# A change to a kernel

A Trainium2 kernel in raw Bass. Each change is traced through the code before it is run; then its result is given, and at the end why.

## The inputs

From the reference program:

~~~python
kernel_name = 'mk_sandwich_d1_jaxref_r8_3e604d'
~~~

The reference program's inputs, by name, type and shape:

~~~text
L0_attn_x: float32 [16, 512, 128]
L0_attn_Wr: float32 [128, 128]
L0_attn_Wk: float32 [128, 128]
L0_attn_Wv: float32 [128, 128]
L0_attn_Wo: float32 [128, 128]
L0_attn_r_mu: float32 [128]
L0_attn_k_mu: float32 [128]
L0_attn_v_mu: float32 [128]
L0_attn_w: float32 [128]
L0_attn_u: float32 [128]
L0_ffn_gate_W: float32 [8, 128]
L0_ffn_w1_e: float32 [8, 128, 512]
L0_ffn_w3_e: float32 [8, 128, 512]
L0_ffn_w2_e: float32 [8, 512, 128]
L0_ffn_w1_s: float32 [8, 128, 64]
L0_ffn_w3_s: float32 [8, 128, 64]
L0_ffn_w2_s: float32 [8, 64, 128]
~~~

## The kernel

This version passes the check below. Parts that the changes do not touch are left out, as marked.

~~~python
from contextlib import ExitStack
import concourse.bass as bass
from concourse import mybir
F32 = mybir.dt.float32
F32R = mybir.dt.float32r
BF16 = mybir.dt.bfloat16
I32 = mybir.dt.int32
ALU = mybir.AluOpType
ACT = mybir.ActivationFunctionType
AX_X = mybir.AxisListType.X
P = 128
EPS = 1e-5
LOWEST = -3.0e38
CONSTS = 21
def wait(eng, sem, value):
    if isinstance(value, int) and value <= 0:
        return
    eng.wait_ge(sem, value)
class Own:
    def __init__(self, eng, sem, per, step, passed=None):
        self.eng, self.sem, self.per, self.base, self.n, self.passed = eng, sem, per, step * per, 0, passed
    def did(self, ins):
        self.n += 1
        ins.then_inc(self.sem, 1)
    def settle(self):
        self.eng.wait_ge(self.sem, self.base + self.n)
        if self.passed is not None:
            self.eng.sem_inc(self.passed, 1)
    def end(self):
        assert self.n == self.per, (self.n, self.per)
def pipeline(eng, count, skew, step, turn=2, new_turn=lambda: None):
    first, last = skew + skew % 2 + 2, count - count % 2
    last -= (last - first) % turn
    for t in range(first):
        step(t, t % turn, t // turn)
    with eng.Fori(0, (last - first) // turn) as i:
        new_turn()
        for n in range(first, first + turn):
            step(turn * i + n, n % turn, i + n // turn)
    new_turn()
    for t in range(last, count + skew):
        step(t, t % turn, t // turn)
def within(t, count):
    return not isinstance(t, int) or 0 <= t < count
def wait_turns(eng, sems, amount, n, at):
    if isinstance(n, int):
        wait(eng, sems[at], amount * (n // len(sems)))
    else:
        eng.wait_ge(sems[at], amount // len(sems) * (n - at))
def build(nc, x_d, Wr_d, Wk_d, Wv_d, Wo_d, rmu_d, kmu_d, vmu_d, w_d, u_d,
          gate_d, w1_d, w3_d, w2_d, w1s_d, w3s_d, w2s_d, out_d):
    NB, T, D = x_d.shape
    E, _, F = w1_d.shape
    NS, _, FS = w1s_d.shape
    J = T // P
    C = F // P
    SEL = 2
    TOK = NB * T
    GROUPS = [(0, 1), (1, 4)] + [(b, b + 4) for b in range(4, NB, 4)]
    SPLITS = 2 * E + 2
    assert D == P and NS * FS == F and NB % 2 == 0 and T == F == 512
    REGION = TOK + P
    SLOTS = SEL * TOK // P + E
    ROWS = E * REGION + E * P
    XW = D + 2
    NOWHERE = float(4 * TOK)
    x_t = x_d.rearrange("b (j p) d -> b p j d", p=P)
    out_t = out_d.rearrange("b (j p) d -> b p j d", p=P)
    xs_d = nc.dram_tensor("xs_rows", [ROWS, XW], F32, kind="Internal").ap()
    ys_d = nc.dram_tensor("ys_rows", [SEL * TOK, D], F32, kind="Internal").ap()
    ys_t = ys_d.rearrange("(b j p k) d -> b p j (k d)", p=P, j=J, k=SEL)
    xfT_d = nc.dram_tensor("xfT_batches", [NB * P, T], F32, kind="Internal").ap()
    with ExitStack() as ctx:
        def sb(name, shape, dt=F32):
            return ctx.enter_context(nc.sbuf_tensor(name, shape, dt))
        def sem(name):
            return ctx.enter_context(nc.semaphore(name))
        def sem2(name):
            return [sem(name + "_even"), sem(name + "_odd")]
        bank = [ctx.enter_context(nc.psum_tensor(f"bank{n}", [P, 512], F32)) for n in range(8)]
        w13h = sb("w13h", [P, E, 2, F], F32R)
# ... lines 82 to 151 left out
        pickedg = sb("pickedg", [P, SEL * J, E])
        gsum = sb("gsum", [P, SEL, J])
        zsum = sb("zsum", [P, J])
        zinv = sb("zinv", [P, J])
        nextrow_i = sb("nextrow_i", [P, E], I32)
        region0 = sb("region0", [P, E])
        tcount = sb("tcount", [P, E])
        tedge = sb("tedge", [P, E, TOK // P])
        tnum = sb("tnum", [P, E])
        tend = sb("tend", [P, E])
        tjump = sb("tjump", [P, E])
        one8 = sb("one8", [P, E])
        slotno = sb("slotno", [P, SLOTS])
        edge0 = sb("edge0", [P, TOK // P])
        past = sb("past", [P, E, SLOTS])
        pastj = sb("pastj", [P, E, SLOTS])
        slot_n = sb("slot_n", [P, SLOTS])
        slot_r = sb("slot_r", [P, SLOTS])
        slot_e = sb("slot_e", [P, SLOTS])
        slot_ne = sb("slot_ne", [P, SLOTS])
        slot_ei = sb("slot_ei", [P, SLOTS], I32)
        slot_row = sb("slot_row", [P, SLOTS], I32)
        xs = sb("xs", [P, 4, XW])
        xsTh = sb("xsTh", [P, 2, P], F32R)
        xsTl = sb("xsTl", [P, 2, P], F32R)
        sg = xT[:, 0, 0:F]
        h = ek
        hT = th
        ys = sb("ys", [P, 2, D])
        yrow = sb("yrow", [P, 4], I32)
        fxT = xfT
        fxTh, fxTl = w13h[:, 0, :, :], w13l[:, 0, :, :]
        fsg = ek
        fh = enk
        y2 = w2[:, 0:4, :, :].rearrange("p (q n) c d -> p q (n c d)", q=2).rearrange("p q (j n) -> p q j n", j=J)
        acc, acc2, fn = xn, ekcnt[:, :, :].rearrange("p q (j d) -> p q j d", d=D), xT[:, 0, 0:J * D].rearrange("p (j d) -> p j d", d=D)
        res = y
        consts, consts0 = sem("consts"), sem("consts0")
        w_small, w_big = sem("w_small"), sem("w_big")
        turned, setup_act, setup_dve = sem("turned"), sem("setup_act"), sem("setup_dve")
        x_in, w13_in = [sem(f"x_in{n}") for n in range(len(GROUPS))], [sem(f"w13_in{n}") for n in range(5)]
        xfT_out, scattered, residual_done = sem2("xfT_out"), sem2("scattered"), sem("residual_done")
        hi_ready, lo_ready = sem("hi_ready"), sem("lo_ready")
        ln1_stats, ln1_rstd = sem("ln1_stats"), sem("ln1_rstd")
        ln3_stats, ln3_rstd = sem("ln3_stats"), sem("ln3_rstd")
        ln2_stats, ln2_rstd = sem("ln2_stats"), sem("ln2_rstd")
        xn_ready, xT_psum, xT_ready = sem("xn_ready"), sem("xT_psum"), sem("xT_ready")
        rk_psum, v_psum, exps_ready = sem("rk_psum"), sem("v_psum"), sem("exps_ready")
        ekcnt_ready, y_ready, attn_psum, an_ready = sem("ekcnt_ready"), sem("y_ready"), sem("attn_psum"), sem("an_ready")
        xf_ready, xfT_psum, xfT_ready = sem("xf_ready"), sem("xfT_psum"), sem("xfT_ready")
        logits_psum, ldiff_ready, expl_ready = sem("logits_psum"), sem("ldiff_ready"), sem("expl_ready")
        both_ready, rank_psum, idx_ready = sem("both_ready"), sem("rank_psum"), sem("idx_ready")
        pads_ready, table_ready = sem("pads_ready"), sem("table_ready")
        padded, padded_unused = sem("padded"), sem("padded_unused")
        xs_in, ys_out = [sem(f"xs_in{n}") for n in range(4)], sem2("ys_out")
        xsT_psum, xsTh_ready, xsT_ready = sem("xsT_psum"), sem("xsTh_ready"), sem("xsT_ready")
        g_psum, u_psum, silu_ready, h_ready = sem("g_psum"), sem("u_psum"), sem("silu_ready"), sem("h_ready")
        hT_psum, hT_ready, y_psum, ys_ready = sem("hT_psum"), sem("hT_ready"), sem("y_psum"), sem("ys_ready")
        yrow_ready = sem("yrow_ready")
        f_in, y2_in, out_done = sem2("f_in"), sem2("y2_in"), sem2("out_done")
        fxTh_ready, fxT_ready = sem("fxTh_ready"), sem("fxT_ready")
        fgu_psum, fsilu, fh_ready = sem("fgu_psum"), sem("fsilu"), sem("fh_ready")
        down_done, shared_used = sem("down_done"), sem("shared_used")
        fstats, frstd, fn_ready, res_ready = sem("fstats"), sem("frstd"), sem("fn_ready"), sem("res_ready")
        own = {k: sem("own_" + k) for k in ("stats1", "ln3", "mix", "ln2", "route", "place", "table", "pool1", "pool3", "pool2",
                                            "acc", "fln", "poolf")}
        act_passed, pool_passed, dve_passed = sem("act_passed"), sem("pool_passed"), sem("dve_passed")
        block = ctx.enter_context(nc.Block())
        ps_xT, ps_xfT, ps_r, ps_k, ps_attn, ps_small = (bank[n] for n in (0, 1, 2, 3, 6, 7))
        ps_v = (bank[4], bank[5])
        ps_logits = ps_small[:, 0:J * E]
        ps_rank = ps_small[:, J * E:2 * J * E]
        ps_total = ps_small[:, 2 * J * E:2 * J * E + E]
        ps_xsT, ps_g, ps_u, ps_hT, ps_y = (bank[n] for n in (0, 1, 2, 3, 4))
        ps_fg, ps_fu, ps_sh = bank[0:2], bank[2:4], bank[4:6]
        def xcols(b):
            v = x_all[:, b, :] if isinstance(b, int) else x_all[:, bass.ds(b, 1), :].rearrange("p a n -> p (a n)")
            return v.rearrange("p (j d) -> p j d", d=D)
        def weight(n):
            half = E // 2
            raw_w = stage[:, n // half % 2, n % half, :]
            if n >= 2 * E:
                return sh_h[:, n - 2 * E, :], sh_l[:, n - 2 * E, :], raw_w
            return w13h[:, n % E, n // E, :], w13l[:, n % E, n // E, :], raw_w
        def first_groups(t):
            return {0: [1], 1: [2, 3], 2: [4]}.get(t, []) if isinstance(t, int) else []
        def splits(t):
            return {1: range(0, E), 2: range(E, 2 * E), 3: range(2 * E, SPLITS)}.get(t, ()) if isinstance(t, int) else ()
        def group_of(b):
            return sum(b >= end for _, end in GROUPS)
        @block.sync
        def _(sp):
            for n, wd in enumerate((Wr_d, Wk_d, Wv_d, Wo_d)):
                sp.dma_start(raw[:, n, :], wd).then_inc(w_small, 16)
            sp.dma_start(xcols(0), x_t[0]).then_inc(x_in[0], 16)
            sp.dma_start(gate_raw[:, :], gate_d).then_inc(w_small, 16)
            for n, vd in enumerate((rmu_d, kmu_d, vmu_d)):
                sp.dma_start(mu[:, n:n + 1], vd.rearrange("(d a) -> d a", a=1)).then_inc(w_small, 16)
            sp.dma_start(wvec[:, :], w_d.rearrange("(d a) -> d a", a=1)).then_inc(w_small, 16)
            sp.dma_start(uvec[:, :], u_d.rearrange("(d a) -> d a", a=1)).then_inc(w_small, 16)
            def load_x(g):
                for b in range(*GROUPS[g]):
                    sp.dma_start(xcols(b), x_t[b]).then_inc(x_in[g], 16)
            def load_w13(n):
                wait(sp, lo_ready, E // 2 * (n - 1))
                if n == 4:
                    for k, wd in enumerate((w1s_d, w3s_d)):
                        sp.dma_start(stage[:, n % 2, k, :].rearrange("p (n f) -> p n f", f=FS), wd.rearrange("n d f -> d n f"))\
                          .then_inc(w13_in[n], 16)
                else:
                    some = slice(n % 2 * (E // 2), (n % 2 + 1) * (E // 2))
                    sp.dma_start(stage[:, n % 2, :, :], (w3_d if n // 2 else w1_d)[some].rearrange("e d f -> d e f"))\
                      .then_inc(w13_in[n], 16)
            for load, n in ((load_x, 1), (load_w13, 0), (load_w13, 1), (load_x, 2), (load_x, 3),
                            (load_w13, 2), (load_x, 4), (load_w13, 3), (load_w13, 4)):
                load(n)
            sp.wait_ge(lo_ready, SPLITS)
            sp.dma_start(w2[:, :, :, :], w2_d.rearrange("e (c f) d -> f e c d", f=P)).then_inc(w_big, 16)
            sp.dma_start(w2s[:, :, :], w2s_d.rearrange("n f d -> (n f) d").rearrange("(c f) d -> f c d", f=P))\
              .then_inc(w_big, 16)
            def mix(t, par, half):
                c = t - 5
                if within(c, NB):
                    sp.wait_ge(xfT_ready, c + 1)
                    sp.dma_start(xfT_d[c * P:(c + 1) * P, :] if isinstance(c, int) else xfT_d[bass.ds(c * P, P), :],
                                 xfT[:, 1 - par, :]).then_inc(xfT_out[1 - par], 16)
            pipeline(sp, NB, 5, mix)
            sp.wait_ge(pads_ready, 1)
            for e in range(E):
                row = sp.value_load(nextrow_i[0:1, e:e + 1], min_val=0, max_val=E * REGION - P)
                sp.dma_start(xs_d[bass.ds(row, P), :], zrow[:, :]).then_inc(padded, 16)
            sp.wait_ge(table_ready, 1)
            for q in range(2):
                sp.wait_ge(scattered[q], NB // 2 * SEL * J * 16)
            sp.wait_ge(padded, E * 16)
            sp.wait_ge(padded_unused, 16)
            def load_slot(k, at, turn):
                if within(k, SLOTS):
                    wait(sp, xsT_psum, k - 3)
                    wait(sp, yrow_ready, k - 3)
                    row = sp.value_load(slot_row[0:1, k:k + 1] if isinstance(k, int) else slot_row[0:1, bass.ds(k, 1)],
                                        min_val=0, max_val=ROWS - P)
                    sp.dma_start(xs[:, at, :], xs_d[bass.ds(row, P), :]).then_inc(xs_in[at], 16)
            pipeline(sp, SLOTS, 4, load_slot, turn=4)
            for q in range(2):
                sp.wait_ge(xfT_out[q], NB // 2 * 16)
            def carry(n, par, half):
                if within(n, NB):
                    wait(sp, fxT_ready, n - 1)
                    sp.dma_start(fxT[:, par, :], xfT_d[n * P:(n + 1) * P, :] if isinstance(n, int)
                                 else xfT_d[bass.ds(n * P, P), :]).then_inc(f_in[par], 16)
                if isinstance(n, int) and n == 1:
                    for q in range(2):
                        sp.wait_ge(ys_out[q], SLOTS // 2 * 16)
                b = n - 1
                if within(b, NB):
                    wait(sp, shared_used, b - 1)
                    src = ys_t[b] if isinstance(b, int) else ys_t[bass.ds(b, 1)].rearrange("a p j d -> p (a j) d")
                    sp.dma_start(y2[:, 1 - par, :, :], src).then_inc(y2_in[1 - par], 16)
                o = n - 4
                if within(o, NB):
                    sp.wait_ge(res_ready, o + 1)
                    dst = out_t[o] if isinstance(o, int) else out_t[bass.ds(o, 1)].rearrange("a p j d -> p (a j) d")
                    sp.dma_start(dst, res[:, par, :].rearrange("p (j d) -> p j d", d=D)).then_inc(out_done[par], 16)
            pipeline(sp, NB, 4, carry)
            for q in range(2):
                sp.wait_ge(out_done[q], NB // 2 * 16)
        @block.gpsimd
        def _(pool):
            g = nc.gpsimd
            g.memset(ident[:, :], 0.0).then_inc(consts0, 1)
            g.memset(upper[:, :], 0.0).then_inc(consts0, 1)
            n = 0
            def const(ins):
                nonlocal n
                n += 1
                ins.then_inc(consts, 1)
            def numbers(out, pattern, base=0, per_partition=0):
                const(g.iota(out, pattern=pattern, base=base, channel_multiplier=per_partition,
                             allow_small_or_imprecise_dtypes=True))
            for tile, value in ((ones[:, :], 1.0), (zrow[:, 0:D], 0.0), (zrow[:, D:D + 1], NOWHERE),
                                (zrow[:, D + 1:XW], 0.0), (mhalf[:, :], -0.5), (one8[:, :], 1.0),
                                (xT[:, 0, 0:2], 0.0), (xT[:, 1, 0:2], 0.0), (Aprev[:, 0:2], 0.0), (Bprev[:, 0:2], 0.0),
                                (cnt[:, 0:1], 0.0)):
                const(g.memset(tile, value))
            numbers(first[:, :, :], [[0, J], [-1, E]], base=E)
            numbers(cnt[:, 1:T], [[1, T - 1]])
            numbers(nextrow[:, :], [[REGION, E]])
            numbers(region0[:, :], [[REGION, E]])
            numbers(slotno[:, :], [[1, SLOTS]])
            numbers(edge0[:, :], [[P, TOK // P]])
            for q in range(2):
                numbers(xf[:, q, :, D], [[2 * P, J]], base=2 * T * (q - 2), per_partition=2)
            pool.wait_ge(consts0, 2)
            const(g.affine_select(out=ident[:, :], in_=ident[:, :], compare_op=ALU.not_equal, fill=1.0, base=0,
                                  pattern=[[-1, P]], channel_multiplier=1))
            const(g.affine_select(out=upper[:, :], in_=upper[:, :], compare_op=ALU.is_ge, fill=1.0, base=0,
                                  pattern=[[-1, P]], channel_multiplier=1))
            assert n == CONSTS
            pool.wait_ge(consts, CONSTS)
            pool.dma_start(xs_d[E * REGION:ROWS, :].rearrange("(a p) d -> p a d", p=P),
                           zrow[:, :].rearrange("p (a d) -> p a d", a=1).to_broadcast([P, E, XW])).then_inc(padded_unused, 16)
            def rsqrt(me, stats_sem, count, ve, nm, rs, nb, done, width):
                pool.wait_ge(stats_sem, count)
                pool.sem_inc(pool_passed, 1)
                me.did(g.tensor_tensor(rs, ve, mhalf[:, 0:width], ALU.pow))
                me.settle()
                g.tensor_tensor(nb, nm, rs, ALU.mult).then_inc(done, 1)
                me.end()
            def rsqrt1(g):
                tiles = slice(GROUPS[g][0] * J, GROUPS[g][1] * J)
                rsqrt(Own(pool, own["pool1"], 1, g, pool_passed), ln1_stats, g + 1,
                      veps1[:, tiles], nmean1[:, tiles], rstd1[:, tiles], nbias1[:, tiles], ln1_rstd,
                      tiles.stop - tiles.start)
            rsqrt1(0)
            def step(t, par, half):
                m, b, r, c, d = t - 2, t - 3, t - 4, t - 5, t - 6
                def scatter(k, q):
                    for j in range(J):
                        pool.indirect_dma_start(
                            xs_d[:, :], bass.IndirectOffsetOnAxis(ap=idx[:, q, k * J + j:k * J + j + 1], axis=0),
                            xf[:, q, j, :], None).then_inc(scattered[q], 16)
                if within(d, NB):
                    scatter(1, par)
                if within(r, NB):
                    rsqrt(Own(pool, own["pool3"], 1, r, pool_passed), ln3_stats, r + 1,
                          veps3[:, par, :], nmean3[:, par, :], rstd3[:, par, :], nbias3[:, par, :], ln3_rstd, J)
                if within(b, NB):
                    rsqrt(Own(pool, own["pool2"], 1, b, pool_passed), ln2_stats, b + 1,
                          veps2[:, :], nmean2[:, :], rstd2[:, :], nbias2[:, :], ln2_rstd, J)
                for group in first_groups(t):
                    rsqrt1(group)
                if within(m, NB):
                    pool.wait_ge(exps_ready, m + 1)
                    pool.sem_inc(pool_passed, 1)
                    wait(pool, y_ready, m - 1)
                    pool.sem_inc(pool_passed, 1)
                    g.tensor_tensor(ekcnt[:, par, :], ek[:, par, :], cnt[:, :], ALU.mult).then_inc(ekcnt_ready, 1)
                if within(c, NB):
                    pool.wait_ge(idx_ready, c + 1)
                    pool.sem_inc(pool_passed, 1)
                    scatter(0, 1 - par)
            pipeline(pool, NB, 6, step)
            def spread(k, at, turn):
                pool.wait_ge(ys_ready, k + 1)
                pool.sem_inc(pool_passed, 1)
                pool.indirect_dma_start(ys_d[:, :], bass.IndirectOffsetOnAxis(ap=yrow[:, at:at + 1], axis=0),
                                        ys[:, at % 2, :], None, bounds_check=SEL * TOK - 1, oob_is_err=False)\
                    .then_inc(ys_out[at % 2], 16)
            pipeline(pool, SLOTS, 0, spread, turn=4)
            def last_norm(b, par, half):
                if within(b, NB):
                    rsqrt(Own(pool, own["poolf"], 1, b, pool_passed), fstats, b + 1,
                          veps2[:, :], nmean2[:, :], rstd2[:, :], nbias2[:, :], frstd, J)
            pipeline(pool, NB, 0, last_norm)
        @block.scalar
        def _(act):
            s = nc.scalar
            act.wait_ge(w_small, 160)
            s.activation(eu[:, :], uvec[:, :], ACT.Exp).then_inc(setup_act, 1)
            act.wait_ge(setup_dve, 2)
            s.activation(decay[:, :], wfull[:, :], ACT.Exp, scale=-1.0).then_inc(setup_act, 1)
            s.activation(grow[:, :], wfull[:, :], ACT.Exp).then_inc(setup_act, 1)
            act.wait_ge(consts, CONSTS)
            def tiles_of(small, b):
                return small[:, b * J:(b + 1) * J] if isinstance(b, int) else small[:, bass.ds(b * J, J)]
            def norm(dst, src, rs, nb):
                for j in range(J):
                    last = s.activation(dst(j), src[:, j, :], ACT.Identity, bias=nb[:, j:j + 1], scale=rs[:, j:j + 1])
                return last
            def step(t, par, half):
                a, m, b, r, c = t - 1, t - 2, t - 3, t - 4, t - 5
                q = 1 - par
                if within(c, NB):
                    wait(act, logits_psum, c - 1)
                    wait_turns(act, xfT_out, 16, c, q)
                    act.wait_ge(xfT_psum, c + 1)
                    s.activation(xfT[:, q, :], ps_xfT[:, :], ACT.Copy).then_inc(xfT_ready, 1)
                if within(m, NB):
                    act.wait_ge(rk_psum, m + 1)
                    wait(act, y_ready, m - 1)
                    wait(act, ekcnt_ready, m - 1)
                    s.activation(th[:, par, :], ps_r[:, :], ACT.Tanh, scale=0.5)
                    s.activation(enk[:, par, :], ps_k[:, :], ACT.Exp, scale=-1.0)
                    s.activation(ek[:, par, :], ps_k[:, :], ACT.Exp).then_inc(exps_ready, 1)
                if within(c, NB):
                    act.wait_ge(ldiff_ready, c + 1)
                    s.activation(expl[:, q, :], ldiff[:, :, :].rearrange("p j e -> p (j e)"), ACT.Exp)\
                     .then_inc(expl_ready, 1)
                if within(a, NB):
                    act.wait_ge(ln1_rstd, group_of(a) + 1 if isinstance(a, int) else len(GROUPS))
                    wait(act, xT_psum, a)
                    act.sem_inc(act_passed, 1)
                    norm(lambda j: xn[:, j, :], xcols(a), tiles_of(rstd1, a), tiles_of(nbias1, a)).then_inc(xn_ready, 1)
                    wait(act, v_psum, a - 1)
                    act.wait_ge(xT_psum, a + 1)
                    s.activation(xT[:, q, 2:T + 2], ps_xT[:, :], ACT.Copy).then_inc(xT_ready, 1)
                for n in splits(t):
                    if n % (E // 2) == 0:
                        act.wait_ge(w13_in[n // (E // 2)], 32 if n == 2 * E else 16)
                        act.sem_inc(act_passed, 1)
                    hi, _, raw_w = weight(n)
                    s.activation(hi, raw_w, ACT.Copy).then_inc(hi_ready, 1)
                if within(r, NB):
                    wait_turns(act, scattered, SEL * J * 16, r, par)
                    act.wait_ge(ln3_rstd, r + 1)
                    act.sem_inc(act_passed, 1)
                    norm(lambda j: xf[:, par, j, 0:D], xcols(r), rstd3[:, par, :], nbias3[:, par, :])\
                        .then_inc(xf_ready, 1)
                if within(b, NB):
                    wait(act, residual_done, b)
                    act.wait_ge(ln2_rstd, b + 1)
                    norm(lambda j: an[:, j, :], ps_attn[:, :].rearrange("p (j d) -> p j d", d=D), rstd2, nbias2)\
                        .then_inc(an_ready, 1)
            pipeline(act, NB, 5, step)
            act.wait_ge(y_ready, NB)
            act.wait_ge(v_psum, NB)
            def tile(k, par, half):
                if within(k - 4, SLOTS):
                    act.wait_ge(yrow_ready, k - 3)
                    wait_turns(act, ys_out, 16, k - 4, par)
                    act.wait_ge(y_psum, k - 3)
                    s.activation(ys[:, par, :], ps_y[:, 0:D], ACT.Copy).then_inc(ys_ready, 1)
                if within(k - 3, SLOTS):
# ... lines 476 to 488 left out
            act.wait_ge(hT_psum, SLOTS)
            def shared(t, par, half):
                m, r = t - 1, t - 3
                def silu(c):
                    if within(m, NB):
                        act.wait_ge(fgu_psum, C * m + (c + 1))
                        wait(act, fh_ready, C * m + (c - 1))
                        s.activation(fsg[:, c % 2, :], ps_fg[c % 2][:, :], ACT.Silu).then_inc(fsilu, 1)
                def part(js):
                    if within(r, NB):
                        for j in js:
                            last = s.activation(fn[:, j, :], acc2[:, 1 - par, j, :], ACT.Identity,
                                                bias=nbias2[:, j:j + 1], scale=rstd2[:, j:j + 1])
                        return last
                silu(0)
                if within(r, NB):
# ... lines 505 to 512 left out
                if within(t, NB):
                    act.wait_ge(f_in[par], 16 * half + 16)
                    wait(act, fgu_psum, C * (t - 1))
                    s.activation(fxTh[:, par, :], fxT[:, par, :], ACT.Copy).then_inc(fxTh_ready, 1)
# ... lines 517 to 519 left out
        def _(pe):
# ... lines 521 to 526 left out
            pe.wait_ge(setup_dve, 11)
            def step(t, par, half):
                a, m, b, c = t - 1, t - 2, t - 3, t - 5
                def project(n, dst):
                    p.matmul(dst[:, :], mix_w[:, n, 0, :], xT[:, par, 2:T + 2], start=True, stop=False)
                    return p.matmul(dst[:, :], mix_w[:, n, 1, :], xT[:, par, 1:T + 1], start=False, stop=True)
                if within(m, NB):
                    pe.wait_ge(xT_ready, m + 1)
# ... lines 535 to 575 left out
            def split(dst, left, right, last_stop=True):
                (lh, ll), (rh, rl) = left, right
                p.matmul(dst, ll, rh, start=True, stop=False)
                p.matmul(dst, lh, rl, start=False, stop=False)
                return p.matmul(dst, lh, rh, start=False, stop=True)
            pe.wait_ge(w_big, 32)
            pe.wait_ge(lo_ready, 2 * E)
            pe.wait_ge(table_ready, 1)
            def expert(k):
                return pe.value_load(slot_ei[0:1, k:k + 1] if isinstance(k, int) else slot_ei[0:1, bass.ds(k, 1)],
                                     min_val=0, max_val=E - 1)
            known = []
            def tile(k, at, turn):
                q = 1 - at % 2
                def up(dst, n):
                    wh, wl = (w[:, bass.ds(known[-1], 1), n, :].rearrange("p a f -> p (a f)") for w in (w13h, w13l))
                    return split(dst[:, :], (xsTh[:, q, :], xsTl[:, q, :]), (wh, wl))
                known.append(expert(k - 1) if within(k - 1, SLOTS) else None)
                if within(k - 3, SLOTS):
                    wait(pe, h_ready, k - 2)
# ... lines 596 to 598 left out
                if within(k - 1, SLOTS):
                    if isinstance(k, int) and k == 1:
                        pe.wait_ge(xsT_ready, 1)
                    else:
                        pe.wait_ge(h_ready, k - 1)
                    up(ps_g, 0).then_inc(g_psum, 1)
# ... lines 605 to 609 left out
                if within(k - 3, SLOTS):
                    e3 = known[-3] if len(known) >= 3 else expert(k - 3)
                    pe.wait_ge(hT_ready, k - 2)
                    for c in range(C):
# ... lines 614 to 619 left out
            pe.wait_ge(ys_ready, SLOTS)
            def shared(m, par, half):
                def up(c):
                    wait(pe, fh_ready, C * m + (c - 1))
                    x = (fxTh[:, par, :], fxTl[:, par, :])
                    for n, dst in enumerate((ps_fg, ps_fu)):
                        last = split(dst[c % 2][:, :], (sh_h[:, n, c * P:(c + 1) * P], sh_l[:, n, c * P:(c + 1) * P]), x)
                    last.then_inc(fgu_psum, 1)
                def down(b, q, c):
                    pe.wait_ge(fh_ready, C * b + (c + 1))
                    if c == 0:
                        wait(pe, shared_used, b - 1)
                    for j in range(J):
                        last = p.matmul(ps_sh[q][:, j * P:(j + 1) * P], fh[:, c % 2, j * P:(j + 1) * P], w2s[:, c, :],
                                        start=(c == 0 and j == 0), stop=(c == C - 1), skip_group_check=True)
                    last.then_inc(down_done, 1)
# ... lines 636 to 646 left out
        def _(dve):
            v = nc.vector
            stats1 = Own(dve, own["stats1"], NB * J + len(GROUPS), 0)
            def first_stats(g):
                start, stop = GROUPS[g]
                dve.wait_ge(x_in[g], 16 * (stop - start))
                dve.sem_inc(dve_passed, 1)
                for b in range(start, stop):
                    for j in range(J):
                        stats1.did(v.bn_stats(st1[:, (b - start) * J + j, :], xcols(b)[:, j, :]))
                stats1.settle()
                dve.sem_inc(dve_passed, 1)
                for n in range((stop - start) * J):
                    last = v.bn_aggr(mv1[:, start * J + n, :], st1[:, n, :])
                stats1.did(last)
                stats1.settle()
                tiles = slice(start * J, stop * J)
                v.tensor_scalar(veps1[:, tiles], mv1[:, tiles, 1], EPS, None, ALU.add)
                v.tensor_scalar(nmean1[:, tiles], mv1[:, tiles, 0], -1.0, None, ALU.mult).then_inc(ln1_stats, 1)
# ... lines 666 to 681 left out
            def over(small):
                return small.rearrange("p (j a) -> p j a", a=1).to_broadcast([P, J, E])
            def step(t, par, half):
                m, b, r, c = t - 2, t - 3, t - 4, t - 5
# ... lines 686 to 697 left out
                best = xf[:, cp, :, D + 1]
                def low(n):
                    hi, lo, raw_w = weight(n)
                    dve.wait_ge(hi_ready, n + 1)
                    v.tensor_tensor(lo, raw_w, hi.bitcast(F32), ALU.subtract).then_inc(lo_ready, 1)
                def m_ekv():
                    dve.wait_ge(v_psum, m + 1)
                    mix_next.did(v.tensor_tensor(ekv[:, :], ps_v[par][:, :], ek[:, par, :], ALU.mult))
                def m_bprev():
                    dve.wait_ge(exps_ready, m + 1)
                    mix_next.did(v.tensor_tensor_scan(Bprev[:, 2:T], grow[:, 1:T - 1], enk[:, par, 1:T - 1], 0.0,
                                                      ALU.mult, ALU.add))
                def m_vb():
                    mix.settle()
                    mix.did(v.tensor_tensor(vb[:, :], ekv[:, :], Bprev[:, :], ALU.mult))
                def m_aprev():
                    mix.did(v.tensor_tensor_scan(Aprev[:, 2:T], decay[:, 1:T - 1], ekv[:, 1:T - 1], 0.0,
                                                 ALU.mult, ALU.add))
                def m_cnt():
                    mix.settle()
                    dve.wait_ge(ekcnt_ready, b + 1)
                    mix.did(v.tensor_tensor(vb[:, :], vb[:, :], ekcnt[:, bp, :], ALU.add))
                def m_wkv():
                    mix.settle()
                    mix.did(v.scalar_tensor_tensor(out=vb[:, :], in0=vb[:, :], scalar=eu[:, 0:1], in1=Aprev[:, :],
                                                   op0=ALU.mult, op1=ALU.add))
                def m_y():
                    mix.settle()
                    mix.end()
                    wait(dve, attn_psum, b - 1)
                    v.scalar_tensor_tensor(out=y[:, bp, :], in0=th[:, bp, :], scalar=1.0, in1=vb[:, :],
                                           op0=ALU.add, op1=ALU.mult).then_inc(y_ready, 1)
                def l_stats(j):
                    if j == 0:
                        dve.wait_ge(attn_psum, b + 1)
                        dve.sem_inc(dve_passed, 1)
                    ln2.did(v.bn_stats(st2[:, j, :], ps_attn[:, j * P:(j + 1) * P]))
                def l_aggr():
                    ln2.settle()
                    dve.sem_inc(dve_passed, 1)
                    for j in range(J):
                        last = v.bn_aggr(mv2[:, j, :], st2[:, j, :])
                    ln2.did(last)
                def l_done():
                    ln2.settle()
                    ln2.end()
                    wait(dve, an_ready, b)
                    v.tensor_scalar(veps2[:, :], mv2[:, :, 1], EPS, None, ALU.add)
                    v.tensor_scalar(nmean2[:, :], mv2[:, :, 0], -1.0, None, ALU.mult).then_inc(ln2_stats, 1)
                def r_max():
                    dve.wait_ge(logits_psum, c + 1)
                    route.did(v.tensor_reduce(lmax[:, :], logits, AX_X, ALU.max))
                def r_diff():
                    route.settle()
                    wait(dve, expl_ready, c)
                    v.tensor_tensor(ldiff[:, :, :], logits, over(lmax[:, :]), ALU.subtract).then_inc(ldiff_ready, 1)
                def r_cand():
                    dve.wait_ge(ldiff_ready, c + 1)
                    route.did(v.scalar_tensor_tensor(out=cand[:, :, :], in0=ldiff[:, :, :], scalar=0.0,
                                                     in1=first[:, :, :], op0=ALU.is_equal, op1=ALU.mult))
                def r_best():
                    route.settle()
                    wait_turns(dve, scattered, SEL * J * 16, c, cp)
                    route.did(v.tensor_reduce(best, cand[:, :, :], AX_X, ALU.max))
                def r_one():
                    route.settle()
                    route.did(v.tensor_tensor(one, cand[:, :, :], over(best), ALU.is_equal))
                def r_rest():
                    route.settle()
                    route.did(v.scalar_tensor_tensor(out=rest[:, :, :], in0=one, scalar=LOWEST, in1=ldiff[:, :, :],
                                                     op0=ALU.mult, op1=ALU.add))
                def r_rmax():
                    route.settle()
                    route.did(v.tensor_reduce(rmax[:, :], rest[:, :, :], AX_X, ALU.max))
                def r_cand2():
                    route.settle()
                    route.did(v.tensor_tensor(cand2[:, :, :], rest[:, :, :], over(rmax[:, :]), ALU.is_equal))
                def r_cand3():
                    route.settle()
                    route.did(v.tensor_tensor(cand3[:, :, :], cand2[:, :, :], first[:, :, :], ALU.mult))
                def r_best2():
                    route.settle()
                    route.did(v.tensor_reduce(cbest2[:, :], cand3[:, :, :], AX_X, ALU.max))
                def r_two():
                    route.settle()
                    route.did(v.tensor_tensor(two, cand3[:, :, :], over(cbest2[:, :]), ALU.is_equal))
                def r_both():
                    route.settle()
                    route.end()
                    v.tensor_tensor(both[:, :], chosen[:, 0, :], chosen[:, 1, :], ALU.add).then_inc(both_ready, 1)
                def twice(x):
                    return x.rearrange("p (a n) -> p a n", a=1).to_broadcast([P, SEL, J * E])
                def p_gates():
                    dve.wait_ge(expl_ready, c + 1)
                    place.did(v.tensor_tensor(pickedg[:, :, :].rearrange("p (k j) e -> p k (j e)", k=SEL), chosen[:, :, :],
                                              twice(expl[:, cp, :]), ALU.mult))
                    place.did(v.tensor_reduce(zsum[:, :], expl[:, cp, :].rearrange("p (j e) -> p j e", e=E), AX_X, ALU.add))
                    place.did(v.tensor_scalar(xf[:, cp, :, D], xf[:, cp, :, D], float(2 * 2 * T), None, ALU.add))
                def p_sums():
                    place.settle()
                    place.did(v.tensor_reduce(gsum[:, :, :].rearrange("p k j -> p (k j)"), pickedg[:, :, :], AX_X, ALU.add))
                    place.did(v.reciprocal(zinv[:, :], zsum[:, :]))
                def p_rank():
                    dve.wait_ge(rank_psum, c + 1)
                    place.did(v.tensor_tensor(rank[:, :, :], ps_rank.rearrange("p (j e) -> p j e", e=E),
                                              nextrow[:, :].rearrange("p (a e) -> p a e", a=1).to_broadcast([P, J, E]),
                                              ALU.add))
                def p_gates2():
                    place.settle()
                    place.did(v.tensor_tensor(nextrow[:, :], ps_total, nextrow[:, :], ALU.add))
                    eight = slice(c * 8, c * 8 + 8) if isinstance(c, int) else bass.ds(c * 8, 8)
                    place.did(v.scalar_tensor_tensor(
                        out=gates_all[:, eight].rearrange("p (k j) -> p k j", k=SEL), in0=gsum[:, :, :], scalar=0.5,
                        in1=zinv[:, :].rearrange("p (a j) -> p a j", a=1).to_broadcast([P, SEL, J]),
                        op0=ALU.mult, op1=ALU.mult))
                def p_pick():
                    place.did(v.tensor_tensor(picked[:, :, :].rearrange("p (k j) e -> p k (j e)", k=SEL), chosen[:, :, :],
                                              twice(rank[:, :, :].rearrange("p j e -> p (j e)")), ALU.mult))
                def p_rows():
                    place.settle()
                    place.did(v.tensor_reduce(posf[:, :], picked[:, :, :], AX_X, ALU.add))
                    place.settle()
                    place.end()
                    v.tensor_copy(idx[:, cp, :], posf[:, :]).then_inc(idx_ready, 1)
                def residual():
                    dve.wait_ge(an_ready, r + 1)
                    rsd.did(v.tensor_tensor(xcols(r), an[:, :, :], xcols(r), ALU.add))
                    rsd.settle()
                    rsd.end()
                def third_stats():
                    dve.sem_inc(dve_passed, 1)
                    for j in range(J):
                        ln3.did(v.bn_stats(st3[:, j, :], xcols(r)[:, j, :]))
                def third_aggr():
                    ln3.settle()
                    dve.sem_inc(dve_passed, 1)
                    wait(dve, xf_ready, r - 1)
                    dve.sem_inc(dve_passed, 1)
                    for j in range(J):
                        last = v.bn_aggr(mv3[:, rp, j, :], st3[:, j, :])
                    ln3.did(last)
                    ln3.settle()
                    ln3.end()
                    v.tensor_scalar(veps3[:, rp, :], mv3[:, rp, :, 1], EPS, None, ALU.add)
                    v.tensor_scalar(nmean3[:, rp, :], mv3[:, rp, :, 0], -1.0, None, ALU.mult).then_inc(ln3_stats, 1)
                def run(has, *parts):
                    if has:
                        for part in parts:
                            part() if callable(part) else part[0](*part[1:])
                run(has_b, m_vb, m_aprev, m_cnt, m_wkv, m_y)
                run(has_r, residual, third_stats, third_aggr)
                for n in splits(t):
                    low(n)
                for j in range(J):
                    run(has_b, (l_stats, j))
                run(has_c, r_max)
                run(has_b, l_aggr)
                run(has_c, r_diff)
                run(has_b, l_done)
                run(has_c, r_cand)
                run(has_m, m_bprev)
                run(has_c, r_best, r_one, r_rest)
                run(has_m, m_ekv)
                run(has_c, r_rmax, r_cand2, r_cand3, r_best2, r_two, r_both, p_gates, p_sums, p_rank, p_gates2, p_pick,
                    p_rows)
                for g in first_groups(t):
                    first_stats(g)
            pipeline(dve, NB, 5, step)
            dc = Own(dve, own["table"], 12, 0)
            def do(ins):
                dc.did(ins)
                dc.settle()
            dve.wait_ge(own["place"], NB * 10)
            v.tensor_copy(nextrow_i[:, :], nextrow[:, :]).then_inc(pads_ready, 1)
            dve.wait_ge(w_big, 32)
            dc.did(v.tensor_scalar(w2s[:, :, :], w2s[:, :, :], 0.5 / NS, None, ALU.mult))
            do(v.tensor_tensor(tcount[:, :], nextrow[:, :], region0[:, :], ALU.subtract))
            do(v.tensor_tensor(tedge[:, :, :],
                               tcount[:, :].rearrange("p (e a) -> p e a", a=1).to_broadcast([P, E, TOK // P]),
                               edge0[:, :].rearrange("p (a n) -> p a n", a=1).to_broadcast([P, E, TOK // P]), ALU.is_gt))
            do(v.tensor_reduce(tnum[:, :], tedge[:, :, :], AX_X, ALU.add))
            dc.did(v.tensor_tensor_scan(tend[:, :], one8[:, :], tnum[:, :], 0.0, ALU.mult, ALU.add))
            do(v.tensor_scalar(tjump[:, :], tnum[:, :], -float(P), float(REGION), ALU.mult, ALU.add))
            slots = slotno[:, :].rearrange("p (a n) -> p a n", a=1).to_broadcast([P, E, SLOTS])
            do(v.tensor_tensor(past[:, :, :], slots,
                               tend[:, :].rearrange("p (e a) -> p e a", a=1).to_broadcast([P, E, SLOTS]), ALU.is_ge))
            dc.did(v.tensor_reduce(slot_n[:, :], past[:, :, :].rearrange("p e n -> p n e"), AX_X, ALU.add))
            do(v.tensor_tensor(pastj[:, :, :], past[:, :, :],
                               tjump[:, :].rearrange("p (e a) -> p e a", a=1).to_broadcast([P, E, SLOTS]), ALU.mult))
            dc.did(v.tensor_reduce(slot_r[:, :], pastj[:, :, :].rearrange("p e n -> p n e"), AX_X, ALU.add))
            do(v.tensor_scalar(slot_e[:, :], slot_n[:, :], float(E - 1), None, ALU.min))
            do(v.tensor_scalar(slot_ne[:, :], slot_e[:, :], -1.0, float(E), ALU.mult, ALU.add))
            dc.end()
            v.tensor_copy(slot_ei[:, :], slot_e[:, :])
            v.scalar_tensor_tensor(out=slot_row[:, :], in0=slotno[:, :], scalar=float(P), in1=slot_r[:, :],
                                   op0=ALU.mult, op1=ALU.add).then_inc(table_ready, 1)
            def tile(k, at, turn):
                par = at % 2
                if within(k, SLOTS):
                    dve.wait_ge(xsTh_ready, k + 1)
                    v.tensor_tensor(xsTl[:, par, :], ps_xsT[:, 0:P], xsTh[:, par, :].bitcast(F32), ALU.subtract)\
                     .then_inc(xsT_ready, 1)
                if within(k - 1, SLOTS):
                    wait(dve, hT_psum, k - 2)
                    dve.wait_ge(silu_ready, k)
                    dve.wait_ge(u_psum, k)
                    v.tensor_tensor(h[:, 1 - par, :], ps_u[:, :], sg, ALU.mult).then_inc(h_ready, 1)
                if within(k, SLOTS):
                    dve.wait_ge(xs_in[at], 16 * turn + 16)
                    if not isinstance(k, int) or k >= 4:
                        wait_turns(dve, ys_out, 16, k - 2, par)
                    ne = slot_ne[:, k:k + 1] if isinstance(k, int) else slot_ne[:, bass.ds(k, 1)]
                    v.scalar_tensor_tensor(out=yrow[:, at:at + 1], in0=xs[:, at, D + 1:D + 2], scalar=ne,
                                           in1=xs[:, at, D:D + 1], op0=ALU.not_equal, op1=ALU.add).then_inc(yrow_ready, 1)
            pipeline(dve, SLOTS, 4, tile, turn=4)
            dve.wait_ge(ys_ready, SLOTS)
            def combine(t, par, half):
                m, b, r = t - 1, t - 2, t - 3
                acc_own = Own(dve, own["acc"], 3 * J + 1, b)
                has_b = within(b, NB)
                if has_b:
                    gate = [gates_all[:, b * 8 + n:b * 8 + n + 1] if isinstance(b, int)
                            else gates_all[:, bass.ds(b * 8 + n, 1)] for n in range(SEL * J)]
                def hidden(c):
                    if within(m, NB):
                        dve.wait_ge(fsilu, C * m + (c + 1))
                        wait(dve, down_done, C * m + (c - 1))
                        v.tensor_tensor(fh[:, c % 2, :], ps_fu[c % 2][:, :], fsg[:, c % 2, :], ALU.mult)\
                         .then_inc(fh_ready, 1)
                hidden(0)
                if has_b:
                    dve.wait_ge(down_done, C * (b + 1))
                    dve.wait_ge(y2_in[par], 8 * (b - par) + 16 if not isinstance(b, int) else 16 * (b // 2) + 16)
                    for j in range(J):
                        acc_own.did(v.scalar_tensor_tensor(out=acc[:, j, :], in0=y2[:, par, j, 0:D], scalar=gate[j],
                                                           in1=ps_sh[par][:, j * P:(j + 1) * P], op0=ALU.mult, op1=ALU.add))
                hidden(1)
                if has_b:
                    acc_own.settle()
                    wait(dve, fn_ready, b - 1)
                    for j in range(J):
                        acc_own.did(v.scalar_tensor_tensor(out=acc2[:, par, j, :], in0=y2[:, par, j, D:2 * D],
                                                           scalar=gate[J + j], in1=acc[:, j, :], op0=ALU.mult, op1=ALU.add))
                hidden(2)
                if has_b:
                    acc_own.settle()
                    dve.sem_inc(dve_passed, 1)
                    for j in range(J):
                        acc_own.did(v.bn_stats(st2[:, j, :], acc2[:, par, j, :]))
                if within(t, NB):
                    dve.wait_ge(fxTh_ready, t + 1)
# ... lines 949 to 968 left out
_INS = ['L0_attn_x', 'L0_attn_Wr', 'L0_attn_Wk', 'L0_attn_Wv', 'L0_attn_Wo', 'L0_attn_r_mu', 'L0_attn_k_mu',
        'L0_attn_v_mu', 'L0_attn_w', 'L0_attn_u', 'L0_ffn_gate_W', 'L0_ffn_w1_e', 'L0_ffn_w3_e', 'L0_ffn_w2_e',
        'L0_ffn_w1_s', 'L0_ffn_w3_s', 'L0_ffn_w2_s']
_OUTS = [((16, 512, 128), 'float32')]
def kernel(**inputs):
# ... lines 974 to 979 left out
    for name in _INS:
        a = _np.ascontiguousarray(inputs[name])
        arrays[f"in_{name}_dram"] = a
        args.append(nc.dram_tensor(f"in_{name}_dram", a.shape, _mybir.dt.from_np(a.dtype), kind="ExternalInput").ap())
    for i, (shape, dtype) in enumerate(_OUTS):
        dt = _mybir.dt.from_np(_np.dtype(dtype))
        args.append(nc.dram_tensor(f"out_{i}_dram", shape, dt, kind="ExternalOutput").ap())
    build(nc, *args)
    r = _run(nc, [arrays], core_ids=[0])
    return r.results[0]["out_0_dram"]
~~~

## The check

Each version is built for the chip and then run in the instruction-level simulator with its race detector on. The run must end, and the outputs must be finite and agree with the reference within bounds. A version can fail by a data race, a semaphore race, a deadlock, NaN or inf, wrong values, a read of memory that it has not written, or a refusal by the build. The simulator fills memory that was never written with NaN and refuses most reads of bytes that still belong to an earlier tile.

## Change 1, to the kernel above

~~~diff
--- before.py
+++ after.py
@@ -234,9 +234,12 @@
                 return sh_h[:, n - 2 * E, :], sh_l[:, n - 2 * E, :], raw_w
             return w13h[:, n % E, n // E, :], w13l[:, n % E, n // E, :], raw_w
         def first_groups(t):
-            return {0: [1], 1: [2, 3], 2: [4]}.get(t, []) if isinstance(t, int) else []
+            return {0: [1], 1: [2], 2: [3], 5: [4]}.get(t, []) if isinstance(t, int) else []
         def splits(t):
-            return {1: range(0, E), 2: range(E, 2 * E), 3: range(2 * E, SPLITS)}.get(t, ()) if isinstance(t, int) else ()
+            if not isinstance(t, int):
+                return ()
+            half = E // 2
+            return {1: range(0, E), 2: range(E, E + half), 3: range(E + half, 2 * E), 5: range(2 * E, SPLITS)}.get(t, ())
         def group_of(b):
             return sum(b >= end for _, end in GROUPS)
         @block.sync
@@ -379,14 +382,14 @@
                 if within(b, NB):
                     rsqrt(Own(pool, own["pool2"], 1, b, pool_passed), ln2_stats, b + 1,
                           veps2[:, :], nmean2[:, :], rstd2[:, :], nbias2[:, :], ln2_rstd, J)
-                for group in first_groups(t):
-                    rsqrt1(group)
                 if within(m, NB):
                     pool.wait_ge(exps_ready, m + 1)
                     pool.sem_inc(pool_passed, 1)
                     wait(pool, y_ready, m - 1)
                     pool.sem_inc(pool_passed, 1)
                     g.tensor_tensor(ekcnt[:, par, :], ek[:, par, :], cnt[:, :], ALU.mult).then_inc(ekcnt_ready, 1)
+                for group in first_groups(t):
+                    rsqrt1(group)
                 if within(c, NB):
                     pool.wait_ge(idx_ready, c + 1)
                     pool.sem_inc(pool_passed, 1)
@@ -846,8 +849,6 @@
                             part() if callable(part) else part[0](*part[1:])
                 run(has_b, m_vb, m_aprev, m_cnt, m_wkv, m_y)
                 run(has_r, residual, third_stats, third_aggr)
-                for n in splits(t):
-                    low(n)
                 for j in range(J):
                     run(has_b, (l_stats, j))
                 run(has_c, r_max)
@@ -860,6 +861,8 @@
                 run(has_m, m_ekv)
                 run(has_c, r_rmax, r_cand2, r_cand3, r_best2, r_two, r_both, p_gates, p_sums, p_rank, p_gates2, p_pick,
                     p_rows)
+                for n in splits(t):
+                    low(n)
                 for g in first_groups(t):
                     first_stats(g)
             pipeline(dve, NB, 5, step)
~~~

### Trace

1. Hunks in order.
   - `first_groups`: group 2 stays at t=1, group 3 moves from t=1 to t=2, group 4 from t=2 to t=5. This touches st1, mv1, veps1, rstd1, x_in, ln1_stats, ln1_rstd.
   - `splits`: n=8..11 at t=2, 12..15 at t=3, 16..17 at t=5 (E=8, SPLITS=18). This touches stage, w13h/w13l, sh_h/sh_l, hi_ready, lo_ready, w13_in.
   - Pool: `rsqrt1` now follows the ekcnt product.
   - DVE: the `low` loop moves from after `third_aggr` to after `p_rows`, just before `first_stats`.

2. Is t=5 always a Python integer? `first = skew + skew % 2 + 2` gives 8 for skew 5 (DVE, Activation) and 8 for skew 6 (Pool). Steps 0..7 are unrolled, so every entry is visited once. Splits total 8+4+4+2=18 and groups 1..4 appear once, in order; `Own(... own["pool1"], 1, g ...)` keeps its bases 0..4.

3. Are the group statistics in time? Activation takes a=t-1 and waits `group_of(a) + 1`. t=2: a=1 needs 2, made at step 0. t=5: a=4 needs 3, made at step 1. t=7: a=6 needs 3. The loop starts at t=8 and waits 5; group 4 comes from step 5. The tail, a=15, also needs 5. No batch reads rstd1 early.

4. Stage loads. Sync issues w13 loads 0 and 1 without a positive wait, then x groups 2 and 3, then load 2 at `lo_ready` 4, x group 4, load 3 at 8, load 4 at 12, w2 at 18.
   - Step 1: Activation makes hi 1..8 from loads 0 and 1; DVE `low` brings lo to 8. Loads 2 and 3 are released, x group 4 between them.
   - Step 2: n=8 waits `w13_in[2]`; lo becomes 12, releasing load 4 into stage half 0, which n=8..11 last read.
   - Step 3: n=12 waits `w13_in[3]` (12//4=3); lo becomes 16.
   - Step 5: n=16 waits `w13_in[4]` for 32, two DMAs of 16; lo becomes 18.
   Each `low` waits `hi_ready, n + 1`, so lo also covers Activation's read of stage. Overwriting is closed.

5. Could the late `low` close a cycle at step 2 or 3? At step 2 DVE first needs exps_ready 1 and v_psum 1. Activation makes exps before its splits, and PE starts m=0 on xT_ready 1 from Activation's step 1. At step 3 DVE needs attn_psum 1 for l_stats, then hi_ready 16. Activation's split at step 3 precedes its ln2_rstd wait, so it does not need that DVE step's end. The middle of the PE step is left out.

6. Step 5, the tightest. Activation: c=0 needs xfT_psum 1; m=3 needs y_ready 2 and ekcnt_ready 2, both from earlier steps; expl needs ldiff_ready 1, given by r_diff ahead of `low`; then a=4, then hi 17 and 18. DVE before `low` needs an_ready 2 (Activation step 4), expl_ready 1 (before the splits) and rank_psum 1. Nothing DVE asks of Activation there lies after the splits. x_in[4] was issued back at lo 4.

7. Pool step 5: ln3_stats 2, ln2_stats 3, exps_ready 4, y_ready 2, then ln1_stats 5, then idx_ready 1. DVE provides ln1_stats 5 last in step 5 and needs no Pool result made after it. Its step 6 m_cnt needs ekcnt_ready 4, incremented before `rsqrt1(4)`. At step 2, ekcnt waits exps_ready 1 before ln1_stats 4, and neither needs ln1_rstd 4. No cycle.

8. Does holding Sync until lo 18 starve xfT? `mix` cannot store c=0 before DVE's step 5 ends. Activation reuses xfT half 0 at c=2, t=7, through `wait_turns(act, xfT_out, 16, c, q)`. Sync can pass by then, with `xfT_ready` 1 already made.

9. Was the removed position of `low` ordering anything? Its hi_ready wait stood ahead of l_stats, but that has attn_psum, l_done has an_ready, and best has scattered. The steady loop has no splits, so those waits carry it alone. st1 reuse is fenced by `stats1.settle()` after the stats and after the last aggregate; consecutive DVE instructions finish in queue order (strict FIFO, as the Trainium skill's ScalarE/VectorE queue text says), and the counts stay 64+5.

10. Later readers: PE waits w_big 32, issued only after lo 18, so sh_h/sh_l are written. The allocations of stage and sh_h are left out. No operand form or size changes.

11. Riskiest new access: load 4 into stage half 0 while splits spread over steps, closed by `wait(sp, lo_ready, E // 2 * (n - 1))`; the step-5 chain closes by the order in step 6. A pass is forecast.

Verdict before the run: it passes the check (chance of passing: 88 in 100).

### Result

The version passed the check.

## Why change 1 passed

A near version deadlocked:

~~~text
DeadlockException: Deadlock detected!
simulate(): machine quiescent with 8 timeline(s) still parked — deadlock:
  Core 0: DVE waits for ACT, ACT waits for DVE.
  The program has branches, so an instruction said to be still to come may never run.
  Core 0: DVE is stuck at I-4064 (TensorTensor, kernel.py:705): hi_ready (Sem122) is 16 and must be >= 17. ACT I-1302 (Activation, kernel.py:457) would add 1, but comes 9 instructions after I-1289, where ACT is stuck; 1 more instruction would add to it.
[cut]
~~~

From that version to this one:

~~~diff
--- before.py
+++ after.py
@@ -850,6 +850,4 @@
                 run(has_b, m_vb, m_aprev, m_cnt, m_wkv, m_y)
                 run(has_r, residual, third_stats, third_aggr)
-                for n in splits(t):
-                    low(n)
                 for j in range(J):
                     run(has_b, (l_stats, j))
@@ -864,4 +862,6 @@
                 run(has_c, r_rmax, r_cand2, r_cand3, r_best2, r_two, r_both, p_gates, p_sums, p_rank, p_gates2, p_pick,
                     p_rows)
+                for n in splits(t):
+                    low(n)
                 for g in first_groups(t):
                     first_stats(g)
~~~

The tight place is step 5, where the change puts `5: range(2 * E, SPLITS)` beside the first routing batch (c = 0). Activation's order there is: `act.wait_ge(ldiff_ready, c + 1)` for `expl`, then the norm for a = 4, and only then the splits giving `hi_ready` 17 and 18.

DVE produces `ldiff_ready` in `r_diff`. Its loop `for n in splits(t): low(n)` now follows `p_rows`, so `r_diff` runs before `low(16)` waits for `hi_ready` 17.

In the near version `low` stood before `l_stats`, hence before `r_diff`. Its message shows DVE at `TensorTensor` with `hi_ready` 16 needing 17, and ACT stuck 9 instructions ahead of the activation that would add it. ACT's wait is cut from the message; it is likely `ldiff_ready` 1, since `r_diff` then lay behind `low(16)`.

The original kernel kept `low` in the early position safely because its splits ended at step 3, before any c work. The deciding rule comes from the code: each engine's stream is in order, so DVE must give what Activation needs ahead of its splits before waiting on them. A chip run was not made.

The trace in hindsight. The forecast was right. Step 6 decided it: `ldiff_ready` 1 is "given by r_diff ahead of `low`", and the near version's deadlock fits that order.

Step 8 is false in "cannot store c=0 before DVE's step 5 ends": Sync waits for `lo_ready` 18, which `low(17)` gives before `first_stats(4)`, so DVE's step 5 need not have ended. Its conclusion stands.

Step 5 rested partly on left-out PE lines, and step 6 takes PE's counts (`xfT_psum` 1, `rank_psum` 1) without them. The pass settles those doubts for the simulator. Step 9 leaned on queue order for completion; the skill page states strict FIFO for the queue and separately warns that same-engine reads after writes need a semaphore.

To carry over. When one-time work is moved into a later pipeline step, list what the partner engine waits for before its half of that work, and check that this engine produces each item before it waits for that half.
